# A change to a kernel

A Trainium2 kernel in raw Bass. Each change is traced through the code before it is run; then its result is given, and at the end why.

## The reference

~~~python
import numpy as np
import jax
import jax.numpy as jnp
def _softmax(x, axis=-1):
    return jax.nn.softmax(x, axis=axis)
def _gelu(x):
    return jax.nn.gelu(x, approximate=True)
def _silu(x):
    return jax.nn.silu(x)
def _sigmoid(x):
    return jax.nn.sigmoid(x)
def _layernorm(x, axis=-1, eps=1e-05):
    m = jnp.mean(x, axis=axis, keepdims=True)
    v = jnp.var(x, axis=axis, keepdims=True)
    return (x - m) / jnp.sqrt(v + eps)
def _scatter_add(tgt, idx, src, axis=0):
    return tgt.at[idx].add(src)
def _segment_sum(src, seg, n):
    return jax.ops.segment_sum(src, seg, n)
kernel_name = 'mk_cond_resid_d1_seqx_r2_a8e0ed'
def setup_inputs(seed: int=0):
    np.random.seed(seed)
    _w = jnp.asarray
    def _rec_inputs():
        import jax
        import jax.numpy as jnp
        _rk = jax.random.key(seed)
        x = -0.0001546 + 1 * jax.random.normal(jax.random.fold_in(_rk, 1), (8, 512, 512), jnp.float32)
        _lenS = 512 - jax.random.randint(jax.random.fold_in(_rk, 7), (8,), 0, max(1, 512 // 4) + 1, jnp.int32)
        _lenS2 = 512 - jax.random.randint(jax.random.fold_in(_rk, 8), (8,), 0, max(1, 512 // 4) + 1, jnp.int32)
        itok_B_1_98 = jax.random.randint(jax.random.fold_in(_rk, 11), (8,), 1, 99, jnp.int32)
        return (x, itok_B_1_98)
    x, itok_B_1_98 = _rec_inputs()
    def _L0_cond_setup():
        import jax, jax.numpy as jnp
        import numpy as np
        B = 128
        D = 512
        K = 100
        key = jax.random.key(seed)
        kx, kt, ks = jax.random.split(key, 3)
        x = jax.random.normal(kx, (B, D, D), dtype=jnp.float32)
        T = jax.random.normal(kt, (K, D, D), dtype=jnp.float32)
        fwd_steps = jax.random.randint(ks, (B,), 1, K + 1, dtype=jnp.int64)
        return {'x': x, 'fwd_steps': fwd_steps, 'T': T}
    _L0_cond_all = _L0_cond_setup()
    _L0_cond_in = {k: v for k, v in _L0_cond_all.items() if k in ('T',)}
    del _L0_cond_all
    return {'x': x, 'itok_B_1_98': itok_B_1_98, 'L0_cond_T': _L0_cond_in['T']}
def reference(x, itok_B_1_98, L0_cond_T):
    import jax
    import jax.numpy as jnp
    def _L0_cond_ref(x, fwd_steps, T):
        import jax, jax.numpy as jnp
        import numpy as np
        B = 128
        D = 512
        K = 100
        Tb = T[fwd_steps - 1]
        return jnp.einsum('bij,bjk->bik', Tb, x)
    x = x + _L0_cond_ref(x, itok_B_1_98, L0_cond_T)
    return x
_drawn_inputs = setup_inputs
def setup_inputs(seed=0):
    import zlib
    import numpy as np
    out = dict(_drawn_inputs(seed))
    spreads = {}
    factors = {}
    for name, (base, spread) in spreads.items():
        noise = np.random.default_rng([zlib.crc32(name.encode()), seed]).standard_normal(out[name].shape)
        drawn = base * np.exp(spread * noise) if base else spread * noise
        out[name] = jnp.asarray(drawn.astype(out[name].dtype))
    for name, factor in factors.items():
        out[name] = (out[name] * factor).astype(out[name].dtype)
    return out
~~~

## The kernel

This version passes the check below.

~~~python
import concourse.bass as bass
from concourse import mybir
from contextlib import ExitStack
def cond_resid(nc, x, itok, T, out):
    fp32 = mybir.dt.float32
    fp32r = mybir.dt.float32r
    ALU = mybir.AluOpType
    COPY = mybir.ActivationFunctionType.Copy
    B, D, _ = x.shape
    K = T.shape[0]
    P = 128
    N = D // P
    S = 2
    AHEAD = 2
    RADIX = 4096.0
    LEAN = 1.0 - 0.5 / RADIX
    WARM, REWARM = 10, 1
    x_rows = x.rearrange("b (n p) k -> b p n k", p=P)
    out_rows = out.rearrange("b (n p) k -> b p n k", p=P)
    T_rows = T.rearrange("t (n p) j -> t p n j", p=P)
    itok_row = itok.rearrange("(a b) -> a b", a=1)
    ctx = ExitStack()
    with ctx:
        sb = lambda name, shape, dt: ctx.enter_context(nc.sbuf_tensor(name, shape, dt))
        ps = lambda name, shape: ctx.enter_context(nc.psum_tensor(name, shape, fp32))
        sem = lambda name: ctx.enter_context(nc.semaphore(name))
        x_sb = [sb(f"x_sb{s}", [P, N, D], fp32) for s in range(S)]
        T_sb = [sb(f"T_sb{s}", [P, N, D], fp32) for s in range(S)]
        xH = [sb(f"xH{s}", [P, N, D], fp32r) for s in range(S)]
        xL = [sb(f"xL{s}", [P, N, D], fp32r) for s in range(S)]
        xD = [sb(f"xD{s}", [P, N, D], fp32r) for s in range(S)]
        TH = [sb(f"TH{n}", [P, N, P], fp32r) for n in range(N)]
        TH_r = [sb(f"TH_r{n}", [P, N, P], fp32r) for n in range(N)]
        TL = [sb(f"TL{n}", [P, N, P], fp32r) for n in range(N)]
        TD_r = [sb(f"TD_r{n}", [P, N, P], fp32r) for n in range(N)]
        rest = [sb(f"rest{i}", [P, D], fp32) for i in range(2)]
        out_sb = [sb(f"out_sb{n}", [P, D], fp32) for n in range(N)]
        eye = sb("eye", [P, P], fp32)
        turned = [ps(f"turned{i}", [P, N, P]) for i in range(AHEAD)]
        same = [ps(f"same{i}", [P, D]) for i in range(2)]
        diff = [ps(f"diff{i}", [P, D]) for i in range(2)]
        xH_copy = [ps(f"xH_copy{i}", [P, D]) for i in range(2)]
        eye_step = sem("eye_step")
        x_loaded = [[sem(f"x_loaded{s}_{n}") for n in range(N)] for s in range(S)]
        first_T_loaded = [sem(f"first_T_loaded{n}") for n in range(N)]
        T_loaded = [sem(f"T_loaded{s}") for s in range(S)]
        T_turned = sem("T_turned")
        TH_ready = sem("TH_ready")
        TL_ready = sem("TL_ready")
        TD_ready = sem("TD_ready")
        xH_ready = sem("xH_ready")
        xH_copied = sem("xH_copied")
        first_xL_ready = [sem(f"first_xL_ready{n}") for n in range(N)]
        xL_ready = sem("xL_ready")
        xD_ready = sem("xD_ready")
        same_ready = sem("same_ready")
        diff_ready = sem("diff_ready")
        rest_ready = sem("rest_ready")
        sum_ready = sem("sum_ready")
        stored = [sem(f"stored{n}") for n in range(N)]
        block = ctx.enter_context(nc.Block())
        def batches(eng, step):
            for s in range(S):
                step(s, s, True, False)
            with eng.Fori(1, B // S - 1) as pair:
                for s in range(S):
                    step(pair * S + s, s, False, False)
            for s in range(S):
                step(B - S + s, s, False, s == S - 1)
        def of(rows, b):
            return rows[b] if isinstance(b, int) else rows[bass.ds(b, 1)].rearrange("a p n k -> (a p) n k")
        def parts_of_tile(last, n):
            h = 2 if last and n == N - 1 else 1
            return [slice(i * D // h, (i + 1) * D // h) for i in range(h)]
        def load_x(eng, b, s, n):
            eng.dma_start(x_sb[s][:, n], of(x_rows, b)[:, n]).then_inc(x_loaded[s][n], 16)
        @block.sync
        def _(sp):
            def matrix(b):
                t = sp.value_load(itok_row[0:1, bass.ds(b, 1)]) - 1
                t = t + (t < 0) * K
                t = t * (t > 0)
                t = t + (t > K - 1) * (K - 1 - t)
                return sp.snap(t, min_val=0, max_val=K - 1)
            t = matrix(0)
            for n in range(N):
                sp.dma_start(T_sb[0][:, n], of(T_rows, t)[:, n]).then_inc(first_T_loaded[n], 16)
                if n == 0:
                    load_x(sp, 0, 0, N - 1)
            for n in range(N):
                load_x(sp, 1, 1, n)
            sp.dma_start(T_sb[1][:], of(T_rows, matrix(1))).then_inc(T_loaded[1], 16)
            def step(b, s, first, last):
                for n in range(N):
                    for h, k in enumerate(parts_of_tile(last, n)):
                        sp.wait_ge(sum_ready, b * N + n + 1 + h)
                        sp.dma_start(of(out_rows, b)[:, n, k], out_sb[n][:, k]).then_inc(stored[n], 16)
                    if isinstance(b, int) and b >= B - S:
                        continue
                    load_x(sp, b + S, s, n)
                    if n == 1:
                        t = matrix(b + S)
                        sp.wait_ge(T_turned, (b + 1) * N)
                        sp.dma_start(T_sb[s][:], of(T_rows, t)).then_inc(T_loaded[s], 16)
            batches(sp, step)
            for n in range(N):
                sp.wait_ge(stored[n], 16 * (B - 1 + len(parts_of_tile(True, n))))
        @block.scalar
        def _(act):
            def cut_x(b, s, n):
                act.wait_ge(x_loaded[s][n], (b - s) * (16 // S) + 16)
                nc.scalar.activation(xH[s][:, n], x_sb[s][:, n], COPY, scale=LEAN).then_inc(xH_ready, 1)
            def cut_T(t, n):
                act.wait_ge(T_turned, t + 1)
                nc.scalar.activation(TH_r[n][:], turned[n % AHEAD][:], COPY, scale=LEAN / RADIX)
                nc.scalar.activation(TH[n][:], turned[n % AHEAD][:], COPY, scale=LEAN).then_inc(TH_ready, 1)
            def copy_xH(b, s, n, bank_used):
                act.wait_ge(xH_ready, b * N + n + 1)
                if bank_used:
                    act.wait_ge(xD_ready, b * N + n - 1)
                nc.scalar.activation(xH_copy[n % 2][:], xH[s][:, n].bitcast(fp32), COPY).then_inc(xH_copied, 1)
            for n in range(N - 1):
                load_x(act, 0, 0, n)
            for n in range(N - 1):
                cut_x(0, 0, n)
            cut_T(0, 0)
            cut_x(0, 0, N - 1)
            cut_T(1, 1)
            def step(b, s, first, last):
                for n in range(N):
                    if not last:
                        if n == 0 and not (first and s == 0):
                            act.wait_ge(diff_ready, b * N)
                        cut_x(b + 1, (s + 1) % S, n)
                    if not (last and n + AHEAD >= N):
                        cut_T(b * N + n + AHEAD, (n + AHEAD) % N)
                    if not last:
                        copy_xH(b + 1, (s + 1) % S, n, not (first and s == 0 and n < 2))
            batches(act, step)
        @block.gpsimd
        def _(pool):
            nc.gpsimd.memset(eye[:], 0.0).then_inc(eye_step, 1)
            pool.wait_ge(eye_step, 1)
            nc.gpsimd.affine_select(out=eye[:], in_=eye[:], compare_op=ALU.not_equal, fill=1.0,
                                    base=0, pattern=[[-1, P]], channel_multiplier=1).then_inc(eye_step, 1)
            def cut_x(b, s, n, done):
                pool.wait_ge(xH_ready, b * N + n + 1)
                nc.gpsimd.tensor_tensor(xL[s][:, n], x_sb[s][:, n], xH[s][:, n].bitcast(fp32), ALU.subtract
                                        ).then_inc(done, 1)
            def cut_T(t, n):
                pool.wait_ge(TL_ready, t + 1)
                nc.gpsimd.tensor_tensor(TD_r[n][:], TH_r[n][:].bitcast(fp32), TL[n][:].bitcast(fp32), ALU.subtract
                                        ).then_inc(TD_ready, 1)
            for n in range(0, N, 2):
                cut_x(0, 0, n, first_xL_ready[n])
            for n in range(AHEAD):
                cut_T(n, n)
            def step(b, s, first, last):
                for n in range(N):
                    if not last:
                        cut_x(b + 1, (s + 1) % S, n, xL_ready)
                    if not (last and n + AHEAD >= N):
                        cut_T(b * N + n + AHEAD, (n + AHEAD) % N)
            batches(pool, step)
        @block.vector
        def _(dve):
            def first_xL(n):
                dve.wait_ge(xH_ready, n + 1)
                nc.vector.tensor_tensor(xL[0][:, n], x_sb[0][:, n], xH[0][:, n].bitcast(fp32), ALU.subtract
                                        ).then_inc(first_xL_ready[n], 1)
            def first_xD(n):
                dve.wait_ge(first_xL_ready[n], 1)
                nc.vector.scalar_tensor_tensor(xD[0][:, n], xL[0][:, n].bitcast(fp32), -RADIX,
                                               xH[0][:, n].bitcast(fp32), ALU.mult, ALU.add).then_inc(xD_ready, 1)
            def cut_x(b, s, n):
                dve.wait_ge(xL_ready, (b - 1) * N + n + 1)
                dve.wait_ge(xH_copied, (b - 1) * N + n + 1)
                nc.vector.scalar_tensor_tensor(xD[s][:, n], xL[s][:, n].bitcast(fp32), -RADIX, xH_copy[n % 2][:],
                                               ALU.mult, ALU.add).then_inc(xD_ready, 1)
            def cut_T(t, n):
                dve.wait_ge(TH_ready, t + 1)
                nc.vector.tensor_tensor(TL[n][:], turned[n % AHEAD][:], TH[n][:].bitcast(fp32), ALU.subtract
                                        ).then_inc(TL_ready, 1)
            def sum_up(b, s, n, first, last):
                i = n % 2
                dve.wait_ge(diff_ready, b * N + n + 1)
                nc.vector.tensor_tensor(rest[i][:], x_sb[s][:, n], diff[i][:], ALU.subtract).then_inc(rest_ready, 1)
                if not (first and s == 0):
                    dve.wait_ge(stored[n], 16 * b)
                dve.wait_ge(same_ready, b * N + n + 1)
                dve.wait_ge(rest_ready, b * N + n + 1)
                for k in parts_of_tile(last, n):
                    nc.vector.scalar_tensor_tensor(out_sb[n][:, k], same[i][:, k], RADIX + 1.0, rest[i][:, k],
                                                   ALU.mult, ALU.add).then_inc(sum_ready, 1)
            first_xL(1)
            first_xD(1)
            first_xD(0)
            first_xD(2)
            cut_T(0, 0)
            first_xL(3)
            cut_T(1, 1)
            first_xD(3)
            def step(b, s, first, last):
                for n in range(N):
                    if not (last and n + AHEAD >= N):
                        cut_T(b * N + n + AHEAD, (n + AHEAD) % N)
                    if not last:
                        cut_x(b + 1, (s + 1) % S, n)
                    sum_up(b, s, n, first, last)
            batches(dve, step)
        @block.tensor
        def _(pe):
            def warm_up(times):
                for _ in range(times):
                    nc.tensor.matmul(diff[1][:, 0:P], eye[:], eye[:], start=True, stop=True)
            def turn(s, n):
                for j in range(N):
                    done = nc.tensor.transpose(turned[n % AHEAD][:, j], T_sb[s][:, n, j * P:(j + 1) * P], eye[:])
                done.then_inc(T_turned, 1)
            def turn_ahead(b, s, n, first, last):
                m, ahead_s = (n + AHEAD) % N, s if n + AHEAD < N else (s + 1) % S
                if last and n + AHEAD >= N:
                    return
                pe.wait_ge(TL_ready, b * N + n + 1)
                if first and s == 0 and n + AHEAD < N:
                    pe.wait_ge(first_T_loaded[m], 16)
                elif m == 0:
                    pe.wait_ge(T_loaded[ahead_s], (b + 1 - ahead_s) * (16 // S) + 16 * ahead_s)
                turn(ahead_s, m)
            def multiply_same(b, s, n, first):
                pe.wait_ge(TH_ready, b * N + n + 1)
                for j in range(N):
                    if n == 0:
                        pe.wait_ge(xH_ready, b * N + j + 1)
                    nc.tensor.matmul(same[n % 2][:], TH_r[n][:, j], xH[s][:, j], start=(j == 0), stop=False)
                pe.wait_ge(TL_ready, b * N + n + 1)
                for j in range(N):
                    if n == 0 and first and s == 0:
                        pe.wait_ge(first_xL_ready[j], 1)
                    elif n == 0:
                        pe.wait_ge(xL_ready, (b - 1) * N + j + 1)
                    done = nc.tensor.matmul(same[n % 2][:], TL[n][:, j], xL[s][:, j], start=False, stop=(j == N - 1))
                done.then_inc(same_ready, 1)
            def multiply_diff(b, s, n):
                pe.wait_ge(TD_ready, b * N + n + 1)
                for j in range(N):
                    if n == 0:
                        pe.wait_ge(xD_ready, b * N + j + 1)
                    done = nc.tensor.matmul(diff[n % 2][:], TD_r[n][:, j], xD[s][:, j], start=(j == 0),
                                            stop=(j == N - 1))
                done.then_inc(diff_ready, 1)
            pe.wait_ge(eye_step, 2)
            warm_up(WARM)
            for n in range(AHEAD):
                pe.wait_ge(first_T_loaded[n], 16)
                turn(0, n)
                warm_up(REWARM)
            def step(b, s, first, last):
                for n in range(N):
                    if first and s == 0 and n == 0:
                        multiply_same(b, s, n, first)
                        turn_ahead(b, s, n, first, last)
                        multiply_diff(b, s, n)
                        continue
                    turn_ahead(b, s, n, first, last)
                    if not (first and s == 0 and n < 2):
                        pe.wait_ge(sum_ready, b * N + n - 1)
                    if last and n == N - 1:
                        multiply_diff(b, s, n)
                        multiply_same(b, s, n, first)
                    else:
                        multiply_same(b, s, n, first)
                        multiply_diff(b, s, n)
            batches(pe, step)
def kernel(x, itok_B_1_98, L0_cond_T):
    import numpy as np
    import concourse.bacc as bacc
    from concourse.bass_utils import run_bass_kernel_spmd
    nc = bacc.Bacc("TRN2", target_bir_lowering=False, num_devices=1)
    arrays, args = {}, []
    for name, a in (("x", x), ("itok", itok_B_1_98), ("T", L0_cond_T)):
        arrays[name] = np.ascontiguousarray(a)
        args.append(nc.dram_tensor(name, arrays[name].shape, mybir.dt.from_np(arrays[name].dtype),
                                   kind="ExternalInput").ap())
    out = nc.dram_tensor("out", arrays["x"].shape, mybir.dt.float32, kind="ExternalOutput").ap()
    cond_resid(nc, *args, out)
    return run_bass_kernel_spmd(nc, [arrays], core_ids=[0]).results[0]["out"]
~~~

## The check

Each version is built for the chip and then run in the instruction-level simulator with its race detector on. The run must end, and the outputs must be finite and agree with the reference within bounds. A version can fail by a data race, a semaphore race, a deadlock, NaN or inf, wrong values, a read of memory that it has not written, or a refusal by the build. The simulator fills memory that was never written with NaN and refuses most reads of bytes that still belong to an earlier tile.

## Change 1, to the kernel above

~~~diff
--- before.py
+++ after.py
@@ -46,6 +46,7 @@
         T_loaded = [sem(f"T_loaded{s}") for s in range(S)]
         T_turned = sem("T_turned")
         TH_ready = sem("TH_ready")
+        TH_r_ready = sem("TH_r_ready")
         TL_ready = sem("TL_ready")
         TD_ready = sem("TD_ready")
         xH_ready = sem("xH_ready")
@@ -112,8 +113,8 @@
                 nc.scalar.activation(xH[s][:, n], x_sb[s][:, n], COPY, scale=LEAN).then_inc(xH_ready, 1)
             def cut_T(t, n):
                 act.wait_ge(T_turned, t + 1)
-                nc.scalar.activation(TH_r[n][:], turned[n % AHEAD][:], COPY, scale=LEAN / RADIX)
                 nc.scalar.activation(TH[n][:], turned[n % AHEAD][:], COPY, scale=LEAN).then_inc(TH_ready, 1)
+                nc.scalar.activation(TH_r[n][:], turned[n % AHEAD][:], COPY, scale=LEAN / RADIX).then_inc(TH_r_ready, 1)
             def copy_xH(b, s, n, bank_used):
                 act.wait_ge(xH_ready, b * N + n + 1)
                 if bank_used:
@@ -148,6 +149,7 @@
                 nc.gpsimd.tensor_tensor(xL[s][:, n], x_sb[s][:, n], xH[s][:, n].bitcast(fp32), ALU.subtract
                                         ).then_inc(done, 1)
             def cut_T(t, n):
+                pool.wait_ge(TH_r_ready, t + 1)
                 pool.wait_ge(TL_ready, t + 1)
                 nc.gpsimd.tensor_tensor(TD_r[n][:], TH_r[n][:].bitcast(fp32), TL[n][:].bitcast(fp32), ALU.subtract
                                         ).then_inc(TD_ready, 1)
@@ -221,6 +223,7 @@
                 m, ahead_s = (n + AHEAD) % N, s if n + AHEAD < N else (s + 1) % S
                 if last and n + AHEAD >= N:
                     return
+                pe.wait_ge(TH_r_ready, b * N + n + 1)
                 pe.wait_ge(TL_ready, b * N + n + 1)
                 if first and s == 0 and n + AHEAD < N:
                     pe.wait_ge(first_T_loaded[m], 16)
@@ -228,7 +231,7 @@
                     pe.wait_ge(T_loaded[ahead_s], (b + 1 - ahead_s) * (16 // S) + 16 * ahead_s)
                 turn(ahead_s, m)
             def multiply_same(b, s, n, first):
-                pe.wait_ge(TH_ready, b * N + n + 1)
+                pe.wait_ge(TH_r_ready, b * N + n + 1)
                 for j in range(N):
                     if n == 0:
                         pe.wait_ge(xH_ready, b * N + j + 1)
~~~

### Trace

1. Hunks in order.
- Hunk 1 adds the semaphore `TH_r_ready`.
- Hunk 2 swaps the two ScalarE activations in `cut_T`. `TH[n]` is written first and increments `TH_ready`. `TH_r[n]` is written second and increments `TH_r_ready`. Both read the PSUM tile `turned[n % AHEAD]`.
- Hunk 3 adds `pool.wait_ge(TH_r_ready, t + 1)` before the GpSimd write of `TD_r[n]`.
- Hunk 4 adds `pe.wait_ge(TH_r_ready, b * N + n + 1)` in `turn_ahead`.
- Hunk 5 makes `multiply_same` wait on `TH_r_ready` instead of `TH_ready`.

2. Counts. B = 8, N = 4, AHEAD = 2. ScalarE runs `cut_T` for t = 0 and 1 in the prologue. It then runs t = b·4 + n + 2, skipping b = 7 with n = 2, 3, so t ends at 31. Each call increments `TH_r_ready` once, reaching 32. GpSimd waits for t + 1, at most 32. `multiply_same` at b = 7, n = 3 waits for 32. `turn_ahead` waits at most for 30. Every value is reachable, and a single engine increments. The kernel declares about 36 semaphores, against the 256 on the core, of which some are reserved.

3. Does the new wait in `turn_ahead` close a cycle? At b = 0, n = 0 it needs `TH_r_ready` ≥ 1, from `cut_T(0, 0)`, which needs `T_turned` ≥ 1 from the prologue turn. At b = 3, n = 1 it needs 14, from t = 13, whose turn was issued two steps earlier on the PE. ScalarE reaches `TH_r` right after `TH` with no wait between them. No deadlock arises.

4. Is `TH_r[n]` read before it is written? The readers are the GpSimd `tensor_tensor(TD_r[n][:], TH_r[n][:]...)` and the first four matmuls of `multiply_same`. Both now follow a wait on `TH_r_ready` with the tile's count, which closes read-after-write. `multiply_same` never reads `TH`. Its only reader is the VectorE `cut_T`, behind `dve.wait_ge(TH_ready, t + 1)`.

5. Is `turned` overwritten early? `turn_ahead` at (b, n) writes `turned[(n + 2) % 2]`, the bank that held tile t = b·4 + n. It waits on `TH_r_ready` ≥ t + 1 and `TL_ready` ≥ t + 1. The second wait implies `TH_ready` through VectorE. All three readers finish before the transposes.

6. Is `TH_r[m]` for tile t overwritten while tile t − 4 is still read? ScalarE waits on `T_turned` ≥ t + 1. The turn of tile t is issued at PE step t − 2, after `multiply_same` and `multiply_diff` of step t − 4. That `multiply_diff` waited on `TD_ready` ≥ t − 3, so the GpSimd read had completed. The Trainium skill ("PSUM — Partial Sum Buffer") states that matmuls complete in program order, and a transpose is a matmul, so `T_turned` also covers the matmul reads. For `TH[m]`, `TL_ready` ≥ t − 1 precedes that turn and covers the VectorE read of t − 4.

7. Who reads `turned[n % 2]` at the same time? In the passing version both ScalarE reads were issued ahead of the `TH_ready` increment, which sat on the second one, and VectorE started its read only after it. Now `TH_ready` fires after the first activation. VectorE then runs
`dve.wait_ge(TH_ready, t + 1)` and `tensor_tensor(TL[n][:], turned[n % AHEAD][:], TH[n][:]...)`,
while ScalarE runs `activation(TH_r[n][:], turned[n % AHEAD][:], ...)`. The tile is [128, 4, 128] fp32, 2048 bytes per partition: one whole bank on all four quadrants, read in full by both.

8. Does any line order these two reads? Take t = 0. Before `cut_T(0, 0)` VectorE runs `first_xL(1)` and `first_xD(1)`, `first_xD(0)`, `first_xD(2)`. These wait on `xH_ready` ≥ 2 and on `first_xL_ready`, which GpSimd raises after `xH_ready` ≥ 3 at most. Those increments come from `cut_x` calls that ScalarE issues before `cut_T(0, 0)`. VectorE has no wait on `TH_r_ready`. In the other direction, ScalarE has no wait between its two activations, so none on `TL_ready`. The reads are unordered, and both become ready at the same event, the end of the `TH` activation. At a middle trip, t = 14 (b = 3, n = 0), VectorE's earlier waits are `xH_copied` ≥ 12 and `diff_ready` ≥ 12. Both concern work that precedes ScalarE's `cut_T(14)`, so the gap stays open. At t = 31 the preceding `sum_up` waits on `diff_ready` ≥ 29, which falls short of implying `TH_r_ready` ≥ 32.

9. Does read against read count? The Trainium skill ("PSUM — Partial Sum Buffer") states that two engines on one bank and quadrant at once raise `PSUM_COLLISION`. A ScalarE read with a VectorE read is included, and colliding readers get wrong data.

10. Weighing. The counts, the SBUF hazards and the overwrite of `turned` are all closed, and the arithmetic is unchanged. The remaining fault is the unordered ScalarE and VectorE reads of one PSUM bank, present for every tile from t = 0. The forecast is a data race reported as a PSUM bank conflict on `turned0`. The doubt is whether the detector flags two reads.

Verdict before the run: it fails with a data race (chance of passing: 17 in 100).

### Result

The version failed with a data race.

~~~text
PsumBankConflict: PSUM bank conflict (core 0): DVE READ(turned0) and the earlier Activation READ(turned0) both use PSUM bank 0, partitions 0-31, and nothing orders them: the earlier instruction is Activation instruction #8 and engine DVE is only synchronized with Activation instructions through #7.
Prior Instruction I-458 : ACT Activation out=[dt.float32r@TH_r0_set:[[512, 128], [1, 512]]] in=[dt.float32@turned0_set:[[512, 128], [1, 512]], 0, 0.0002441108226776123, 0] func=ActivationFunctionType.Copy  update:S[TH_r_ready]++1
Current Instruction I-872 : DVE TensorTensor wait:S[TH_ready]>=1 out=[dt.float32r@TL0_set:[[512, 128], [1, 512]]] in=[dt.float32@turned0_set:[[512, 128], [1, 512]], dt.float32@TH0_set:[[512, 128], [1, 512]]] op=AluOpType.subtract  update:S[TL_ready]++1
~~~

## Trying a fix

Steps 7 and 8 found this fault. I-872 is the VectorE read of `turned0` behind `TH_ready` >= 1; I-458 is Activation #8, the `TH_r0` read that raises `TH_r_ready`, while VectorE is ordered only through #7. VectorE's `cut_T` must also wait for `TH_r_ready`.

~~~diff
--- before.py
+++ after.py
@@ -182,4 +182,5 @@
             def cut_T(t, n):
                 dve.wait_ge(TH_ready, t + 1)
+                dve.wait_ge(TH_r_ready, t + 1)
                 nc.vector.tensor_tensor(TL[n][:], turned[n % AHEAD][:], TH[n][:].bitcast(fp32), ALU.subtract
                                         ).then_inc(TL_ready, 1)
~~~

The added wait puts every VectorE read of `turned[n % AHEAD]` after both ScalarE reads of the same tile, on either bank and in every batch. `TH_r_ready` reaches t + 1 from the same `cut_T` call, with no wait between the two activations, so no cycle arises, and the largest value waited for stays 32. The later increments come from the same engine in order. The remaining risk is a second fault hidden by the first, which the swapped lines do not suggest. Chance of passing: 95 in 100.

The patched version passed the check.

The run confirms that one added wait on VectorE clears the conflict; the patched version was not run on a chip. The patch cures the fault: it orders the reads and gives up their overlap, while the swap stays. Putting the `TH[n]` activation back last would also do. One phrase is wrong: "the `TH_r0` read". I-458 reads `turned0` and writes `TH_r0`. The `TH_ready` wait kept beside the new one is now redundant.

## Why change 1 failed

The Trainium skill ("PSUM — Partial Sum Buffer") gives the deciding rule: two engines may not use one bank and quadrant at once, even when both only read. Before the change, `TH_ready` sat on the last ScalarE read of the bank, on a queue that the same page calls strict FIFO, so one wait covered both activations.

A chip would be harmed when the reads overlap: the page reports `PSUM_COLLISION`, status 1004, and wrong data for colliding readers (not run on a chip for this kernel).

The trace in hindsight. The forecast before the first run was right. Steps 7 to 9 decided it: they found the pair of reads, found no wait in either direction, and applied the read-against-read rule. The patched version passed with an added wait in VectorE's `cut_T`, which bears them out.

Step 8 has a false detail: "`first_xL_ready`, which GpSimd raises". In the prologue GpSimd raises indices 0 and 2; VectorE's own `first_xL(1)` raises index 1, after `xH_ready` ≥ 2. The finding is unaffected. These counts hold on recount: 36 semaphores, final count 32, highest `turn_ahead` wait 30, waits of 12 at t = 14 and 29 at t = 31.

The result of the change settles the doubt of step 10: the detector flags two reads of one bank.

To carry over. When a change reorders instructions that read a PSUM tile, or moves their semaphore increment, check that each of those reads is still ordered, one way or the other, against every access by another engine to the same bank and quadrant. A wait for the SBUF operand that the other engine needs covers, of the producing engine's reads, only those issued up to the instruction whose increment it waits for.
